# A change to a kernel

A Trainium2 kernel in Tile for eight cores. Each change is traced through the code before it is run; then its result is given, and at the end why.

## The inputs

From the reference program:

~~~python
kernel_name = 'mk_adaln_d1_jaxref_r8_17d791'
~~~

The reference program's inputs, by name, type and shape, before any split over the cores:

~~~text
L0_attn_hidden: bfloat16 [8, 256, 256]
L0_attn_W_pack: bfloat16 [256, 4096]
L0_attn_W_o: bfloat16 [2048, 256]
L0_attn_conv_k: bfloat16 [8, 2]
L0_attn_conv_v: bfloat16 [8, 2]
L0_ffn_w_norm: bfloat16 [256]
L0_ffn_w_router: bfloat16 [256, 32]
L0_ffn_w_gate: bfloat16 [32, 256, 176]
L0_ffn_w_up: bfloat16 [32, 256, 176]
L0_ffn_w_down: bfloat16 [32, 176, 256]
L0_ffn_sw_gate: bfloat16 [256, 704]
L0_ffn_sw_up: bfloat16 [256, 704]
L0_ffn_sw_down: bfloat16 [704, 256]
L0_ffn_w_shared_gate: bfloat16 [256, 1]
L0_c: bfloat16 [8, 256]
L0_wmod: bfloat16 [256, 1536]
~~~

## The kernel

This version passes the check below.

~~~python
import numpy as np
import ml_dtypes
from concourse import mybir
F32 = mybir.dt.float32
BF16 = mybir.dt.bfloat16
FP16 = mybir.dt.float16
F32R = mybir.dt.float32r
ALU = mybir.AluOpType
ACT = mybir.ActivationFunctionType
AX = mybir.AxisListType
GROUP = [list(range(8))]
def input_shard_spec():
    eight = ("core_a", "core_b", "hbm")
    return {
        "L0_attn_hidden": (eight, None, None),
        "L0_c": (eight, None),
        "L0_ffn_w_gate": (eight, None, None),
        "L0_ffn_w_up": (eight, None, None),
        "L0_ffn_w_down": (eight, None, None),
    }
def _tables():
    p = np.arange(128)
    ident = np.eye(128)
    tri = (p[:, None] < p[None, :]).astype(np.float64)
    iota1 = np.broadcast_to(np.arange(1, 129), (128, 128))
    i, j = p[:, None], p[None, :]
    neg = -30000.0
    m0 = np.where(j <= i, 0.0, neg)
    m10 = np.where(j > i, 0.0, neg)
    m11 = np.where(j <= i, 0.0, neg)
    return np.concatenate([ident, tri, iota1, m0, m10, m11], axis=1).astype(np.float16)
def _tables32():
    p = np.arange(128)
    t = np.arange(256)
    inv = 1.0 / 100000.0 ** (np.arange(0, 128, 2, dtype=np.float64) / 128)
    fr = np.outer(inv[p % 64], t)
    cos, sin = np.cos(fr), np.sin(fr)
    return np.concatenate([cos, -sin, sin], axis=1).astype(np.float32)
C_ID, C_TRI, C_IOTA, C_MASK, C_END = 0, 128, 256, 384, 768
SC = 128.0 ** -0.5
def kernel(tc, ins, outs):
    nc = tc.nc
    V, S, G, T = nc.vector, nc.scalar, nc.gpsimd, nc.tensor
    out = outs[0]
    const_dram = nc.inline_tensor(_tables(), name="cst_h")
    rope_dram = nc.inline_tensor(_tables32(), name="cst_rope")
    id32_dram = nc.inline_tensor(np.eye(128, dtype=np.float32), name="cst_id32")
    with tc.sbuf_pool(name="sb", bufs=1) as sb, tc.sbuf_pool(name="wk", bufs=2) as wk, tc.psum_pool(name="ps", bufs=1) as ps:
        def psum(tag, shape=(128, 512), dt=F32):
            return ps.tile(list(shape), dt, tag=tag, bufs={"mm": 2, "s": 3}.get(tag, 1), name="ps_" + tag)
        def mmp():
            return psum("mm")
        x = sb.tile([128, 2, 256], BF16, name="x")
        cT = sb.tile([128, 2], BF16, name="cT")
        wmod = sb.tile([128, 2, 1536], BF16, name="wmod")
        wp = sb.tile([128, 2, 4096], BF16, name="wp", tag="big16")
        cst = sb.tile([128, C_END], FP16, name="cst")
        rope = sb.tile([128, 3, 256], F32, name="rope")
        id32 = sb.tile([128, 128], F32, name="id32")
        wo = sb.tile([128, 16, 256], BF16, name="wo", tag="wo")
        ck32 = sb.tile([128, 4, 2], F32, name="ck32")
        cv32 = sb.tile([128, 8, 2], F32, name="cv32")
        wnorm = sb.tile([128, 256], BF16, name="wnorm")
        wn_c = sb.tile([128, 2], BF16, name="wn_c")
        wr_b = sb.tile([128, 2, 33], BF16, name="wr_b")
        swg = sb.tile([128, 2, 704], BF16, name="swg")
        swu = sb.tile([128, 2, 704], BF16, name="swu")
        swd = sb.tile([128, 6, 256], BF16, name="swd")
        wg = sb.tile([128, 2, 4, 176], BF16, name="wg")
        wu = sb.tile([128, 2, 4, 176], BF16, name="wu")
        wd0 = sb.tile([128, 4, 256], BF16, name="wd0")
        wd1 = sb.tile([48, 4, 256], BF16, name="wd1")
        D = nc.sync.dma_start
        E = nc.scalar.dma_start
        hid = ins["L0_attn_hidden"]
        wm_d = ins["L0_wmod"].rearrange("(k p) n -> p k n", p=128)
        wp_d = ins["L0_attn_W_pack"].rearrange("(k p) n -> p k n", p=128)
        def load_w(q, lo, hi):
            q(out=wp[:, :, lo:hi], in_=wp_d[:, :, lo:hi])
        D(out=x[:], in_=hid[0].rearrange("(c p) h -> p c h", p=128))
        E(out=cT[:], in_=ins["L0_c"][0].rearrange("(k p) -> p k", p=128))
        E(out=wmod[:, :, 0:512], in_=wm_d[:, :, 0:512])
        load_w(D, 2048, 2560)
        load_w(D, 0, 512)
        D(out=id32[:], in_=id32_dram[:])
        D(out=rope[:], in_=rope_dram[:].rearrange("p (n t) -> p n t", n=3))
        load_w(D, 512, 1024)
        ckd = ins["L0_attn_conv_k"][:]
        for b in range(2):
            G.dma_start(out=ck32[b * 64:(b + 1) * 64], in_=ckd.rearrange("(P b) w -> b P w", b=2)[b].partition_broadcast(64))
        G.dma_start(out=cv32[:], in_=ins["L0_attn_conv_v"][:].partition_broadcast(128))
        load_w(D, 3072, 4096)
        D(out=cst[:], in_=const_dram[:])
        load_w(D, 2560, 3072)
        load_w(D, 1024, 2048)
        D(out=wmod[:, :, 512:1536], in_=wm_d[:, :, 512:1536])
        D(out=wo[:], in_=ins["L0_attn_W_o"].rearrange("(n p) h -> p n h", p=128))
        D(out=wn_c[:], in_=ins["L0_ffn_w_norm"].rearrange("(k p) -> p k", p=128))
        D(out=wnorm[:], in_=ins["L0_ffn_w_norm"][:].partition_broadcast(128))
        D(out=wr_b[:, :, 0:32], in_=ins["L0_ffn_w_router"].rearrange("(k p) e -> p k e", p=128))
        D(out=wr_b[:, :, 32:33], in_=ins["L0_ffn_w_shared_gate"].rearrange("(k p) e -> p k e", p=128))
        D(out=swg[:], in_=ins["L0_ffn_sw_gate"].rearrange("(k p) f -> p k f", p=128))
        D(out=swu[:], in_=ins["L0_ffn_sw_up"].rearrange("(k p) f -> p k f", p=128))
        D(out=swd[:, 0:5], in_=ins["L0_ffn_sw_down"][0:640].rearrange("(k p) h -> p k h", p=128))
        D(out=swd[0:64, 5], in_=ins["L0_ffn_sw_down"][640:704])
        for k in range(2):
            for w, nm in ((wg, "gate"), (wu, "up")):
                D(out=w[:, k], in_=ins["L0_ffn_w_" + nm][:, k * 128:(k + 1) * 128].rearrange("e p f -> p e f"))
        D(out=wd0[:], in_=ins["L0_ffn_w_down"][:, 0:128].rearrange("e p h -> p e h"))
        D(out=wd1[:], in_=ins["L0_ffn_w_down"][:, 128:176].rearrange("e p h -> p e h"))
        ident = cst[:, C_ID:C_ID + 128]
        tri = cst[:, C_TRI:C_TRI + 128]
        iota1 = cst[:, C_IOTA:C_IOTA + 128]
        mask = cst[:, C_MASK:C_MASK + 384]
        xn = sb.tile([128, 2, 256], BF16, name="xn")
        xall = sb.tile([128, 8, 2, 256], BF16, name="xall")
        wmix = sb.tile([128, 8, 2, 4], BF16, name="wmix")
        wall = sb.tile([128, 8, 2, 4], BF16, name="wall")
        pall0 = sb.tile([128, 8, 256], BF16, name="pall0")
        pall1 = [sb.tile([128, 8, 128], BF16, name="pall1%d" % i) for i in range(2)]
        fin = [sb.tile([128, 256], BF16, name="fin%d" % c) for c in range(2)]
        fall = [sb.tile([128, 8, 256], BF16, name="fall%d" % c) for c in range(2)]
        neghalf = sb.tile([128, 2], F32, name="neghalf")
        G.memset(neghalf[:], -0.5)
        hT = sb.tile([128, 2, 258], F32R, name="hT")
        zero2 = sb.tile([128, 2, 2], F32, name="zero2")
        G.memset(zero2[:], 0.0)
        G.tensor_copy(hT[:, :, 0:2], zero2[:])
        rotk = [sb.tile([128, 2, 257], F32, name="rotk%d" % P, tag="rotk%d" % P) for P in range(2)]
        for P in range(2):
            G.memset(rotk[P][:, :, 0:1], 0.0)
        def ln_stats(src, nm, eng=None):
            st = wk.tile([128, 2, 6], F32, name="st" + nm)
            mv = sb.tile([128, 2, 2], F32, name="mv" + nm)
            rs = sb.tile([128, 2], F32, name="rs" + nm)
            for c in range(2):
                V.bn_stats(st[:, c], src[:, c])
            for c in range(2):
                V.bn_aggr(mv[:, c], st[:, c])
            ve = wk.tile([128, 2], F32, name="ve" + nm)
            V.tensor_scalar(ve[:], mv[:, :, 1], 1e-5, None, ALU.add)
            G.tensor_tensor(rs[:], ve[:], neghalf[:], ALU.pow)
            return mv, rs
        def mod_cols(n0, n1, nm):
            pm = mmp()
            pm_v = pm[:, 0:3 * (n1 - n0)].rearrange("p (n k) -> p n k", n=n1 - n0)
            for n in range(n0, n1):
                for k in range(2):
                    T.matmul(pm_v[:, n - n0], lhsT=wmod[:, k, n * 128:(n + 1) * 128], rhs=s3[:, k], start=(k == 0), stop=(k == 1))
            m = sb.tile([128, n1 - n0], F32, name=nm)
            V.tensor_reduce(m[:], pm_v, axis=AX.X, op=ALU.add)
            return m
        w6 = [sb.tile([128, 2, 6, 128], F32R, name="w6_%d" % P, tag="w6", bufs=2) for P in range(4)]
        wv0 = [sb.tile([128, 2, 512], F32R, name="wv0_%d" % n, tag="wv0") for n in range(2)]
        wv1 = [sb.tile([128, 2, 512], F32R, name="wv1_%d" % n, tag="wv1") for n in range(2)]
        cosT = rope[:, 0].unsqueeze(1).to_broadcast([128, 2, 256])
        sin2 = rope[:, 1:3]
        qk = [sb.tile([128, 2, 2, 256], F32R, name="q%d" % P, tag="q%d" % (P % 2)) for P in range(4)]
        kc = [sb.tile([128, 2, 256], F32R, name="kcv%d" % P, tag="kc%d" % (P % 2)) for P in range(4)]
        vv = sb.tile([128, 2, 1024], FP16, name="vv", tag="vv")
        def prep_qk(P, cp):
            for k in range(2):
                cp(w6[P][:, k, 0:2].rearrange("p h (b d) -> p b h d", b=2), wp[:, k, 2048 + P * 256:2304 + P * 256].rearrange("p (b h d) -> p b h d", b=2, h=2))
            for k in range(2):
                cp(w6[P][:, k, 2:6].rearrange("p n (b d) -> p b n d", b=2), wp[:, k, P * 512:(P + 1) * 512].rearrange("p (b n d) -> p b n d", b=2, n=4))
        def prep_v(g, eng1):
            n, sl = g // 4, slice((g % 4) * 128, (g % 4 + 1) * 128)
            src = wp[:, :, 3072 + g * 128:3072 + (g + 1) * 128]
            S.activation(wv0[n][:, :, sl], src, ACT.Copy, scale=cv32[:, g, 0:1])
            eng1.tensor_scalar(wv1[n][:, :, sl], src, cv32[:, g, 1:2], None, ALU.mult)
        def tile_mm(P, i):
            pp = mmp()
            for h in range(2):
                for k in range(2):
                    T.matmul(pp[:, h * 256:(h + 1) * 256], lhsT=w6[P][:, k, i * 2 + h], rhs=hT[:, k, 2:258], start=(k == 0), stop=(k == 1))
            return pp
        def tile_rope(P, i, pp, eng):
            pv = pp[:].rearrange("p (h t) -> p h t", h=2)
            m1 = wk.tile([128, 2, 256], F32, name="m1", bufs=3)
            m2 = wk.tile([128, 2, 256], F32, name="m2", bufs=3)
            V.tensor_tensor(m1[:], pv, cosT, ALU.mult)
            V.tensor_tensor(m2[:], pv[:, ::-1], sin2, ALU.mult)
            if i:
                eng.tensor_tensor(qk[P][:, i - 1], m1[:], m2[:], ALU.add)
            else:
                eng.tensor_tensor(rotk[P % 2][:, :, 1:257], m1[:], m2[:], ALU.add)
        kts = {}
        def tap_k(P):
            kts[P] = wk.tile([128, 2, 256], F32, name="kt")
            S.activation(kts[P][:], rotk[P % 2][:, :, 1:257], ACT.Copy, scale=ck32[:, P, 1:2])
        def fin_k(P):
            V.scalar_tensor_tensor(kc[P][:], rotk[P % 2][:, :, 0:256], ck32[:, P, 0:1], kts[P][:], ALU.mult, ALU.add)
        def stage_v(n, c):
            pp = mmp()
            i = 0
            for k in range(2):
                for sh, w in ((1, wv0[n]), (2, wv1[n])):
                    T.matmul(pp[:], lhsT=hT[:, k, sh + c * 128:sh + (c + 1) * 128], rhs=w[:, k], start=(i == 0), stop=(i == 3))
                    i += 1
            S.copy(vv[:, c, n * 512:(n + 1) * 512], pp[:])
        pairs = [(P, a) for P in range(4) for a in range(2)]
        pss, Pm, sm, Pn, PT, pts, oT, ngs = {}, {}, {}, {}, {}, {}, {}, {}
        cnt = [0]
        blocks = ((0, 0, 128, 0, 128), (1, 128, 384, 128, 256))
        def scores(s):
            P, a = pairs[s]
            pss[s] = [psum("s"), psum("s")]
            for c, lo, hi, q0, k1 in blocks:
                for h in range(2):
                    for b in range(2):
                        r = slice(b * 64, (b + 1) * 64)
                        T.matmul(pss[s][b][:, lo:hi], lhsT=qk[P][r, a, h, q0:q0 + 128], rhs=kc[P][r, h, 0:k1], start=(h == 0), stop=(h == 1))
        def softmax(s):
            sm[s] = wk.tile([128, 2, 2], F32, name="sm", bufs=3)
            Pm[s] = wk.tile([128, 2, 384], FP16, name="Pm", bufs=3)
            for b in range(2):
                ng = wk.tile([128, 2], F32, name="ng", bufs=4)
                sx = wk.tile([128, 384], F32, name="sx", bufs=4)
                for c, lo, hi, q0, k1 in blocks:
                    V.tensor_tensor_reduce(sx[:, lo:hi], pss[s][b][:, lo:hi], mask[:, lo:hi], -SC, 3e38, ALU.add, ALU.min, ng[:, c:c + 1])
                for c, lo, hi, q0, k1 in blocks:
                    S.activation(Pm[s][:, b, lo:hi], sx[:, lo:hi], ACT.Exp, bias=ng[:, c:c + 1], scale=-1.0, accum_out=sm[s][:, b, c:c + 1])
        def norm(s):
            rc = wk.tile([128, 2, 2], F32, name="rc", bufs=3)
            V.reciprocal(rc[:], sm[s][:])
            Pn[s] = wk.tile([128, 2, 384], FP16, name="Pn", bufs=3)
            for b, eng in ((0, V), (1, V)):
                for c, lo, hi, q0, k1 in blocks:
                    eng.tensor_scalar(Pn[s][:, b, lo:hi], Pm[s][:, b, lo:hi], rc[:, b, c:c + 1], None, ALU.mult)
        def transp(s):
            pts[s] = psum("pt", (128, 2, 3, 128), FP16)
            for b in range(2):
                for j in range(3):
                    T.transpose(pts[s][:, b, j], Pn[s][:, b, j * 128:(j + 1) * 128], ident)
        def pt_copy(s):
            PT[s] = wk.tile([128, 2, 3, 128], FP16, name="PT", bufs=2)
            S.copy(PT[s][:], pts[s][:])
        def pvmm(s):
            P, a = pairs[s]
            po = psum("o")
            for b in range(2):
                g = 2 * P + b
                o = po[:, b * 256:(b + 1) * 256]
                T.matmul(o, lhsT=vv[:, 0, g * 128:(g + 1) * 128], rhs=PT[s][:, b, 0:2].rearrange("p j q -> p (j q)"), start=True, stop=False)
                T.matmul(o[:, 128:256], lhsT=vv[:, 1, g * 128:(g + 1) * 128], rhs=PT[s][:, b, 2], start=False, stop=True)
            oT[s] = wk.tile([128, 2, 256], FP16, name="oT", bufs=3)
            S.copy(oT[s][:], po[:].rearrange("p (b t) -> p b t", b=2))
        def wo_mm(s):
            P, a = pairs[s]
            for b in range(2):
                for c in range(2):
                    T.matmul(pav[:, c], lhsT=oT[s][:, b, c * 128:(c + 1) * 128], rhs=wo[:, 4 * P + 2 * b + a], start=(cnt[0] == 0), stop=(cnt[0] == 31), skip_group_check=True)
                    cnt[0] += 1
        with tc.manual_schedule():
            th = sb.tile([128, 2], F32, name="th")
            sil = sb.tile([128, 2], F32, name="sil")
            s3 = sb.tile([128, 2, 3], BF16, name="s3")
            r1 = sb.tile([128, 2], F32, name="r1")
            r2 = sb.tile([128, 2], F32, name="r2")
            hn = sb.tile([128, 2, 256], F32, name="hn", tag="hn")
            S.activation(th[:], cT[:], ACT.Tanh, scale=0.5)
            mv1, rs1 = ln_stats(x, "1")
            V.tensor_scalar(th[:], th[:], 0.5, 0.5, ALU.mult, ALU.add)
            V.tensor_tensor(sil[:], th[:], cT[:], ALU.mult)
            V.tensor_copy(s3[:, :, 0], sil[:])
            V.tensor_tensor(r1[:], sil[:], s3[:, :, 0], ALU.subtract)
            V.tensor_copy(s3[:, :, 1], r1[:])
            V.tensor_tensor(r2[:], r1[:], s3[:, :, 1], ALU.subtract)
            V.tensor_copy(s3[:, :, 2], r2[:])
            for c in range(2):
                V.tensor_scalar(hn[:, c], x[:, c], mv1[:, c, 0:1], rs1[:, c:c + 1], ALU.subtract, ALU.mult)
            mod = mod_cols(0, 4, "mod")
            ca1 = sb.tile([128, 2], F32, name="ca1")
            V.tensor_scalar(ca1[:], mod[:, 2:4], 1.0, None, ALU.add)
            prep_qk(0, V.tensor_copy)
            for k in range(2):
                pt = psum("s", (128, 256), F32)
                for c in range(2):
                    T.transpose(pt[:, c * 128:(c + 1) * 128], hn[:, c, k * 128:(k + 1) * 128], id32[:])
                S.activation(hT[:, k, 2:258], pt[:], ACT.Identity, bias=mod[:, k:k + 1], scale=ca1[:, k:k + 1])
            identb = sb.tile([128, 128], BF16, name="identb")
            ones = sb.tile([128, 128], BF16, name="ones")
            G.memset(ones[:], 1.0)
            iotaT = sb.tile([128, 2048], FP16, name="iotaT")
            G.iota(iotaT[:], pattern=[[1, 2048]], base=0, channel_multiplier=0, allow_small_or_imprecise_dtypes=True)
            ext = sb.tile([128, 16, 6], BF16, name="ext")
            G.iota(ext[:, :, 0:1], pattern=[[0, 16], [0, 1]], base=0, channel_multiplier=1, allow_small_or_imprecise_dtypes=True)
            G.iota(ext[:, :, 1:2], pattern=[[1, 16], [0, 1]], base=0, channel_multiplier=0, allow_small_or_imprecise_dtypes=True)
            rst = sb.tile([128, 4, 16], F32, name="rst")
            G.memset(rst[:], 1.0)
            G.memset(rst[:, :, 0:1], 0.0)
            prep_qk(1, S.copy)
            pps = [tile_mm(0, 0), tile_mm(0, 1)]
            tile_rope(0, 0, pps[0], V)
            tile_rope(0, 1, pps[1], G)
            tap_k(0)
            pps.append(tile_mm(0, 2))
            fin_k(0)
            tile_rope(0, 2, pps[2], G)
            scores(0)
            for g in range(4):
                prep_v(g, V)
            pat = psum("acc")
            pav = pat[:].rearrange("p (c h) -> p c h", c=2)
            extra = {0: [(1, 0), (1, 1)], 1: [(1, 2), (2, 0)], 2: [(2, 1)], 3: [(2, 2), (3, 0)], 4: [(3, 1)], 5: [(3, 2)]}
            for s in range(9):
                tl = [(P, i, tile_mm(P, i)) for P, i in extra.get(s, [])]
                if s < 8:
                    softmax(s)
                if s >= 1:
                    norm(s - 1)
                    transp(s - 1)
                    pt_copy(s - 1)
                for P in range(1, 4):
                    if (P, 0) in extra.get(s - 1, []):
                        fin_k(P)
                if s < 7:
                    scores(s + 1)
                for P, i, pp in tl:
                    tile_rope(P, i, pp, G)
                if s == 0:
                    prep_qk(2, G.tensor_copy)
                    stage_v(0, 0)
                    stage_v(0, 1)
                if s == 2:
                    prep_qk(3, G.tensor_copy)
                if s == 5:
                    G.tensor_copy(identb[:], ident)
                if s >= 1:
                    pvmm(s - 1)
                for P, i, pp in tl:
                    if i == 0:
                        tap_k(P)
                if s == 1:
                    for g in range(4, 8):
                        prep_v(g, G)
                if s == 4:
                    stage_v(1, 0)
                    stage_v(1, 1)
                if s >= 2:
                    wo_mm(s - 2)
                if s == 1:
                    md2 = mod_cols(4, 12, "md2")
                    sgn = sb.tile([128, 2, 2], F32, name="sgn")
                    gcl = sb.tile([128, 2, 2], F32, name="gcl")
                    gv = md2[:].rearrange("p (u w) -> p u w", u=4)[:, ::3]
                    V.tensor_scalar(sgn[:], gv, 0.0, 2.0, ALU.is_ge, ALU.mult)
                    V.scalar_tensor_tensor(gcl[:], sgn[:], -1.0, gv, ALU.add, ALU.mult)
                    V.tensor_scalar(gcl[:], gcl[:], 0.25, None, ALU.max)
                    V.scalar_tensor_tensor(gv, sgn[:], -1.0, gcl[:], ALU.add, ALU.mult)
                    V.tensor_scalar(md2[:, 4:6], md2[:, 4:6], 1.0, None, ALU.add)
                    modb = sb.tile([128, 8, 128], F32, name="modb")
                if 2 <= s < 6:
                    pp = mmp()
                    for i in range(2):
                        bc = wk.tile([128, 128], F32, name="bc", bufs=3)
                        m = 2 * (s - 2) + i
                        G.tensor_copy(bc[:], md2[:, m:m + 1].to_broadcast([128, 128]))
                        T.matmul(pp[:, i * 128:(i + 1) * 128], lhsT=bc[:], rhs=id32[:], start=True, stop=True)
                    S.copy(modb[:, 2 * (s - 2):2 * (s - 1)].rearrange("p n q -> p (n q)"), pp[:, 0:256])
                if s == 6:
                    wr = sb.tile([128, 2, 33], F32, name="wr")
                    wn32 = sb.tile([128, 2], F32, name="wn32")
                    G.tensor_copy(wn32[:], wn_c[:])
                    for k in range(2):
                        G.tensor_scalar(wr[:, k], wr_b[:, k], wn32[:, k:k + 1], None, ALU.mult)
            wo_mm(7)
        gab = [modb[:, o:o + 2].rearrange("p n q -> p (n q)") for o in (0, 6)]
        sbb = modb[:, 2:4].rearrange("p n q -> p (n q)")
        cb1 = modb[:, 4:6].rearrange("p n q -> p (n q)")
        x1 = sb.tile([128, 2, 256], F32, name="x1", tag="kc0")
        h2 = sb.tile([128, 2, 256], F32, name="h2", tag="kc1")
        pre = sb.tile([128, 2, 256], F32, name="pre", tag="rotk1")
        xT = sb.tile([128, 2, 256], F32, name="xT", tag="rotk0")
        xTb = sb.tile([128, 2, 256], BF16, name="xTb")
        sact = sb.tile([128, 6, 256], BF16, name="sact", tag="q0")
        bT = sb.tile([128, 2, 512], BF16, name="bT", tag="q1")
        y = sb.tile([128, 4, 256], BF16, name="y", tag="vv")
        oht = sb.tile([128, 4, 2048], BF16, name="oht", tag="big16")
        part0 = sb.tile([128, 8, 256], BF16, name="part0", tag="wo")
        part1 = [sb.tile([128, 8, 128], BF16, name="part1%d" % i) for i in range(2)]
        a0 = sb.tile([128, 4, 128], BF16, name="a0")
        a1 = sb.tile([48, 4, 128], BF16, name="a1")
        def small(shape, nm, dt=F32):
            return sb.tile(shape, dt, name=nm)
        st2, mv2, ve2 = small([128, 2, 6], "st2"), small([128, 2, 2], "mv2"), small([128, 2], "ve2")
        rs2, ss, rq = small([128, 2], "rs2"), small([128, 2], "ss"), small([128, 2], "rq")
        lg, m8 = small([128, 2, 33], "lg"), small([128, 2, 8], "m8")
        nm, se, rse = small([128, 2], "nm"), small([128, 2], "se"), small([128, 2], "rse")
        ex, pr, sg = small([128, 2, 32], "ex"), small([128, 2, 32], "pr"), small([128, 2], "sg")
        mk, cum, cx = small([128, 4, 16], "mk", BF16), small([128, 4, 16], "cum"), small([128, 4, 16], "cx", BF16)
        val, nval = small([128, 4, 16], "val"), small([128, 4, 16], "nval")
        es, tok = small([128, 4, 6], "es"), small([128, 4], "tok")
        def fl(ap):
            return ap.rearrange("p e j -> p (e j)")
        with tc.collective(replica_groups=GROUP, shared_outs=[xall[:], wall[:], pall0[:], pall1[0][:], pall1[1][:], fall[0][:], fall[1][:]], sems=8) as cc, tc.manual_schedule():
            sem = cc.sems
            t2 = []
            for c in range(2):
                t1 = wk.tile([128, 256], F32, name="t1", tag="m1", bufs=3)
                V.tensor_tensor(t1[:], pav[:, c], gab[0], ALU.mult)
                V.tensor_tensor(x1[:, c], t1[:], x[:, c], ALU.add)
                V.bn_stats(st2[:, c], x1[:, c])
                V.bn_aggr(mv2[:, c], st2[:, c])
                V.tensor_scalar(ve2[:, c:c + 1], mv2[:, c, 1:2], 1e-5, None, ALU.add)
                G.tensor_tensor(rs2[:, c:c + 1], ve2[:, c:c + 1], neghalf[:, 0:1], ALU.pow)
                t2.append(wk.tile([128, 256], F32, name="t2", tag="m2", bufs=3))
                V.scalar_tensor_tensor(t2[c][:], x1[:, c], mv2[:, c, 0:1], cb1, ALU.subtract, ALU.mult)
            ptx = psum("s")
            ptv = ptx[:].rearrange("p (k t) -> p k t", k=2)
            for c in range(2):
                V.scalar_tensor_tensor(h2[:, c], t2[c][:], rs2[:, c:c + 1], sbb, ALU.mult, ALU.add)
                sq = wk.tile([128, 256], F32, name="sq", tag="kt", bufs=2)
                S.activation(sq[:], h2[:, c], ACT.Square, accum_out=ss[:, c:c + 1])
                for k in range(2):
                    T.transpose(ptv[:, k, c * 128:(c + 1) * 128], h2[:, c, k * 128:(k + 1) * 128], id32[:])
            for c in range(2):
                V.tensor_scalar(ss[:, c:c + 1], ss[:, c:c + 1], 1.0 / 256, 1e-6, ALU.mult, ALU.add)
                G.tensor_tensor(rq[:, c:c + 1], ss[:, c:c + 1], neghalf[:, 0:1], ALU.pow)
            S.copy(xT[:, 0], ptv[:, 0])
            V.tensor_copy(xT[:, 1], ptv[:, 1])
            for c in range(2):
                V.scalar_tensor_tensor(xn[:, c], h2[:, c], rq[:, c:c + 1], wnorm[:], ALU.mult, ALU.mult)
            inc = cc.remote_dma_broadcast_einops(xall[:], xn[:], remote_sem=sem[0], repeat="R p c h -> S p R c h")
            pl = psum("o", (128, 2, 33), F32)
            for c in range(2):
                for k in range(2):
                    T.matmul(pl[:, c], lhsT=xT[:, k, c * 128:(c + 1) * 128], rhs=wr[:, k], start=(k == 0), stop=(k == 1))
            for c in range(2):
                V.tensor_scalar(lg[:, c], pl[:, c], rq[:, c:c + 1], None, ALU.mult)
                V.max(m8[:, c], lg[:, c, 0:32])
                V.tensor_scalar(nm[:, c:c + 1], m8[:, c, 0:1], -1.0, None, ALU.mult)
                S.activation(ex[:, c], lg[:, c, 0:32], ACT.Exp, bias=nm[:, c:c + 1], accum_out=se[:, c:c + 1])
            for c in range(2):
                V.reciprocal(rse[:, c:c + 1], se[:, c:c + 1])
                V.tensor_scalar(pr[:, c], ex[:, c], rse[:, c:c + 1], 1e-30, ALU.mult, ALU.max)
                V.scalar_tensor_tensor(wmix[:, :, c], lg[:, c, 0:32].rearrange("p (s e) -> p s e", s=8), m8[:, c, 3:4], pr[:, c].rearrange("p (s e) -> p s e", s=8), ALU.is_ge, ALU.mult)
            incw = cc.remote_dma_broadcast_einops(wall[:], wmix[:], remote_sem=sem[1], rearrange="R p S c e -> S p R c e")
            ptb = psum("pt", (128, 2, 256), BF16)
            for k in range(2):
                for c in range(2):
                    T.transpose(ptb[:, k, c * 128:(c + 1) * 128], xn[:, c, k * 128:(k + 1) * 128], identb[:])
            S.copy(xTb[:], ptb[:])
            S.activation(sg[:], lg[:, :, 32], ACT.Tanh, scale=0.5)
            def shared_gu(f):
                n = 128 if f < 5 else 64
                pp = mmp()
                for i, w in ((0, swg), (1, swu)):
                    for k in range(2):
                        T.matmul(pp[0:n, i * 256:(i + 1) * 256], lhsT=w[:, k, f * 128:f * 128 + n], rhs=xTb[:, k], start=(k == 0), stop=(k == 1))
                sl = wk.tile([128, 256], F32, name="sl", tag="m1", bufs=3)
                S.activation(sl[0:n], pp[0:n, 0:256], ACT.Silu)
                V.tensor_tensor(sact[0:n, f], sl[0:n], pp[0:n, 256:512], ALU.mult)
            for f in range(3):
                shared_gu(f)
            cc.wait_inc(sem[1], incw, acquire=[wall[:]])
            V.tensor_scalar(mk[:], wall[:].rearrange("p r c e -> p e (r c)"), 0.0, None, ALU.is_gt)
            V.tensor_tensor_scan(fl(cum[:]), fl(rst[:]), fl(mk[:]), 0.0, ALU.mult, ALU.add)
            V.tensor_tensor(cx[:], cum[:], mk[:], ALU.subtract)
            G.tensor_copy(ext[:, :, 2:6], wall[:].rearrange("p r c e -> p (r c) e"))
            pp = psum("o", (128, 64), F32)
            T.matmul(pp[:], lhsT=tri, rhs=fl(mk[:]), start=True, stop=False)
            T.matmul(pp[:], lhsT=ones[:], rhs=fl(cx[:]), start=False, stop=True)
            V.scalar_tensor_tensor(fl(val[:]), pp[:], 1.0, fl(mk[:]), ALU.add, ALU.mult)
            V.tensor_scalar(nval[:], val[:], -1.0, None, ALU.mult)
            cc.wait_inc(sem[0], inc, acquire=[xall[:]])
            xv = xall[:].rearrange("p r c h -> p (r c) h")
            pd = [psum("s"), psum("s")]
            pes = psum("acc", (128, 4, 6), F32)
            for j in range(16):
                oh = wk.tile([128, 4, 128], BF16, name="oh", bufs=6)
                for e in range(4):
                    if e < 3 or j == 0:
                        V.tensor_scalar(oh[:, e], iota1, val[:, e, j:j + 1], None, ALU.is_equal)
                    elif j % 2:
                        G.tensor_scalar(oh[:, e], iota1, val[:, e, j:j + 1], None, ALU.is_equal)
                    else:
                        ab = wk.tile([128, 128], F32, name="ab", tag="bc", bufs=3)
                        S.activation(ab[:], iota1, ACT.Abs, bias=nval[:, e, j:j + 1])
                        S.activation(oh[:, e], ab[:], ACT.Relu, bias=1.0, scale=-1.0)
                for k in range(2):
                    T.matmul(pd[k][:], lhsT=xv[:, j, k * 128:(k + 1) * 128], rhs=oh[:].rearrange("p e s -> p (e s)"), start=(j == 0), stop=(j == 15))
                for e in range(4):
                    T.matmul(pes[:, e], lhsT=oh[:, e], rhs=ext[:, j], start=(j == 0 and e == 0), stop=(j == 15 and e == 3), skip_group_check=True)
            S.copy(bT[:, 0], pd[0][:])
            V.tensor_copy(bT[:, 1], pd[1][:])
            V.tensor_copy(es[:], pes[:])
            V.scalar_tensor_tensor(tok[:], es[:, :, 1], 128.0, es[:, :, 0], ALU.mult, ALU.add)
            def one_hot_t(e):
                V.tensor_scalar(oht[:, e], iotaT[:], tok[:, e:e + 1], None, ALU.is_equal)
            shared_gu(3)
            for ep in range(2):
                for n, o, dst in ((128, 0, a0), (48, 128, a1)):
                    pg = psum("s")
                    pgv = pg[:].rearrange("p (w e s) -> p w e s", w=2, e=2)
                    for e2 in range(2):
                        e = 2 * ep + e2
                        for wi, w in ((0, wg), (1, wu)):
                            for k in range(2):
                                T.matmul(pgv[0:n, wi, e2], lhsT=w[:, k, e, o:o + n], rhs=bT[:, k, e * 128:(e + 1) * 128], start=(k == 0), stop=(k == 1))
                    sl = wk.tile([128, 256], F32, name="sl2", tag="m2", bufs=3)
                    S.activation(sl[0:n], pg[0:n, 0:256], ACT.Silu)
                    V.tensor_tensor(dst[:, 2 * ep:2 * ep + 2].rearrange("p e s -> p (e s)"), sl[0:n], pg[0:n, 256:512], ALU.mult)
                    one_hot_t(2 * ep + (1 if o else 0))
            shared_gu(4)
            for ep in range(2):
                pp = psum("s")
                for e2 in range(2):
                    e = 2 * ep + e2
                    T.matmul(pp[:, e2 * 256:(e2 + 1) * 256], lhsT=a0[:, e], rhs=wd0[:, e], start=True, stop=False)
                    T.matmul(pp[:, e2 * 256:(e2 + 1) * 256], lhsT=a1[:, e], rhs=wd1[:, e], start=False, stop=True)
                S.activation(y[:, 2 * ep], pp[:, 0:256], ACT.Copy, scale=es[:, 2 * ep, 2 + 2 * ep:3 + 2 * ep])
                V.tensor_scalar(y[:, 2 * ep + 1], pp[:, 256:512], es[:, 2 * ep + 1, 3 + 2 * ep:4 + 2 * ep], None, ALU.mult)
            shared_gu(5)
            tags = ["pt", "o", "acc", "s", "s", "s", "mm", "mm"]
            ti = [0]
            def evac(dst, src):
                if ti[0] % 2:
                    S.copy(dst, src)
                else:
                    V.tensor_copy(dst, src)
            def next_bank():
                t = tags[ti[0] % 8]
                ti[0] += 1
                return psum(t)
            for r0 in range(0, 8, 2):
                pp = next_bank()
                for r in range(2):
                    j = (r0 + r) * 2
                    for e in range(4):
                        T.matmul(pp[:, r * 256:(r + 1) * 256], lhsT=oht[:, e, j * 128:(j + 1) * 128], rhs=y[:, e], start=(e == 0), stop=(e == 3))
                evac(part0[:, r0:r0 + 2].rearrange("p r h -> p (r h)"), pp[:])
            inc0 = cc.remote_dma_broadcast_einops(pall0[:], part0[:], remote_sem=sem[2], rearrange="R p S h -> S p R h")
            inc1 = []
            for q in range(2):
                for r0 in range(0, 8, 4):
                    pp = next_bank()
                    for r in range(4):
                        j = (r0 + r) * 2 + 1
                        for e in range(4):
                            T.matmul(pp[:, r * 128:(r + 1) * 128], lhsT=oht[:, e, j * 128:(j + 1) * 128], rhs=y[:, e, q * 128:(q + 1) * 128], start=(e == 0), stop=(e == 3))
                    evac(part1[q][:, r0:r0 + 4].rearrange("p r h -> p (r h)"), pp[:])
                inc1.append(cc.remote_dma_broadcast_einops(pall1[q][:], part1[q][:], remote_sem=sem[3 + q], rearrange="R p S h -> S p R h"))
            V.tensor_scalar(sg[:], sg[:], 0.5, 0.5, ALU.mult, ALU.add)
            for c in range(2):
                pp = next_bank()
                for f in range(6):
                    n = 128 if f < 5 else 64
                    T.matmul(pp[:, 0:256], lhsT=sact[0:n, f, c * 128:(c + 1) * 128], rhs=swd[0:n, f], start=(f == 0), stop=(f == 5))
                V.scalar_tensor_tensor(pre[:, c], pp[:, 0:256], sg[:, c:c + 1], h2[:, c], ALU.mult, ALU.add)
                V.tensor_tensor(pre[:, c], pre[:, c], gab[1], ALU.mult)
                V.tensor_tensor(pre[:, c], pre[:, c], x1[:, c], ALU.add)
            def finish(c, lo, hi, src):
                pp = next_bank()
                for r in range(8):
                    T.matmul(pp[:, 0:hi - lo], lhsT=identb[:], rhs=src[:, r], start=(r == 0), stop=(r == 7))
                t3 = wk.tile([128, 256], F32, name="t3", tag="m1", bufs=3)
                V.tensor_tensor(t3[:, lo:hi], pp[:, 0:hi - lo], gab[1][:, lo:hi], ALU.mult)
                V.tensor_tensor(fin[c][:, lo:hi], t3[:, lo:hi], pre[:, c, lo:hi], ALU.add)
            def gather(c, q):
                incf = cc.remote_dma_broadcast_einops(fall[c][:], fin[c][:], remote_sem=sem[5 + c], repeat="R p h -> S p R h")
                cc.wait_inc(sem[5 + c], incf, acquire=[fall[c][:]])
                q(out=out[:, c * 128:(c + 1) * 128].rearrange("r p h -> p r h"), in_=fall[c][:])
            cc.wait_inc(sem[2], inc0, acquire=[pall0[:]])
            finish(0, 0, 256, pall0)
            gather(0, D)
            for q in range(2):
                cc.wait_inc(sem[3 + q], inc1[q], acquire=[pall1[q][:]])
                finish(1, q * 128, (q + 1) * 128, pall1[q])
            gather(1, D)
~~~

## The check

Each version is built for the chip and then run in the instruction-level simulator with its race detector on. The run must end, and the outputs must be finite and agree with the reference within bounds. A version can fail by a data race, a semaphore race, a deadlock, NaN or inf, wrong values, a read of memory that it has not written, or a refusal by the build. The simulator fills memory that was never written with NaN and refuses most reads of bytes that still belong to an earlier tile. Tile gives a tile its slot at its first write; tiles of one tag take their slots in the order in which the code first writes them, while other ready work may be reordered; a deadlock over slots is found when the kernel is built.

## Change 1, to the kernel above

~~~diff
--- before.py
+++ after.py
@@ -123,6 +123,12 @@
         neghalf = sb.tile([128, 2], F32, name="neghalf")
         G.memset(neghalf[:], -0.5)
         hT = sb.tile([128, 2, 258], F32R, name="hT")
+        wrm = sb.tile([128, 512], BF16, name="wrm")
+        V.memset(wrm[:], 0.0)
+        wos = sb.tile([128, 16, 256], FP16, name="wos")
+        def warm(ps_ap, n):
+            for _ in range(n):
+                T.matmul(ps_ap, lhsT=wrm[:, 0:128], rhs=wrm[:, 0:ps_ap.shape[-1]], start=True, stop=True, skip_group_check=True)
         zero2 = sb.tile([128, 2, 2], F32, name="zero2")
         G.memset(zero2[:], 0.0)
         G.tensor_copy(hT[:, :, 0:2], zero2[:])
@@ -137,9 +143,7 @@
                 V.bn_stats(st[:, c], src[:, c])
             for c in range(2):
                 V.bn_aggr(mv[:, c], st[:, c])
-            ve = wk.tile([128, 2], F32, name="ve" + nm)
-            V.tensor_scalar(ve[:], mv[:, :, 1], 1e-5, None, ALU.add)
-            G.tensor_tensor(rs[:], ve[:], neghalf[:], ALU.pow)
+            G.tensor_scalar(rs[:], mv[:, :, 1], 1e-5, -0.5, ALU.add, ALU.pow)
             return mv, rs
         def mod_cols(n0, n1, nm):
             pm = mmp()
@@ -200,7 +204,6 @@
             S.copy(vv[:, c, n * 512:(n + 1) * 512], pp[:])
         pairs = [(P, a) for P in range(4) for a in range(2)]
         pss, Pm, sm, Pn, PT, pts, oT, ngs = {}, {}, {}, {}, {}, {}, {}, {}
-        cnt = [0]
         blocks = ((0, 0, 128, 0, 128), (1, 128, 384, 128, 256))
         def scores(s):
             P, a = pairs[s]
@@ -238,6 +241,7 @@
         def pvmm(s):
             P, a = pairs[s]
             po = psum("o")
+            warm(po[:], 2)
             for b in range(2):
                 g = 2 * P + b
                 o = po[:, b * 256:(b + 1) * 256]
@@ -249,8 +253,12 @@
             P, a = pairs[s]
             for b in range(2):
                 for c in range(2):
-                    T.matmul(pav[:, c], lhsT=oT[s][:, b, c * 128:(c + 1) * 128], rhs=wo[:, 4 * P + 2 * b + a], start=(cnt[0] == 0), stop=(cnt[0] == 31), skip_group_check=True)
-                    cnt[0] += 1
+                    T.matmul(pav[:, c], lhsT=oT[s][:, b, c * 128:(c + 1) * 128], rhs=wos[:, 4 * P + 2 * b + a], start=False, stop=(s == 7 and b == 1 and c == 1), skip_group_check=True)
+        def scale_wo(s):
+            P, a = pairs[s]
+            for b in range(2):
+                n = 4 * P + 2 * b + a
+                G.tensor_tensor(wos[:, n], wo[:, n], modb[:, 0:2].rearrange("p n q -> p (n q)"), ALU.mult)
         with tc.manual_schedule():
             th = sb.tile([128, 2], F32, name="th")
             sil = sb.tile([128, 2], F32, name="sil")
@@ -258,6 +266,7 @@
             r1 = sb.tile([128, 2], F32, name="r1")
             r2 = sb.tile([128, 2], F32, name="r2")
             hn = sb.tile([128, 2, 256], F32, name="hn", tag="hn")
+            warm(psum("o")[:], 7)
             S.activation(th[:], cT[:], ACT.Tanh, scale=0.5)
             mv1, rs1 = ln_stats(x, "1")
             V.tensor_scalar(th[:], th[:], 0.5, 0.5, ALU.mult, ALU.add)
@@ -302,6 +311,18 @@
                 prep_v(g, V)
             pat = psum("acc")
             pav = pat[:].rearrange("p (c h) -> p c h", c=2)
+            md2 = mod_cols(4, 12, "md2")
+            sgn = sb.tile([128, 2, 2], F32, name="sgn")
+            gcl = sb.tile([128, 2, 2], F32, name="gcl")
+            gv = md2[:].rearrange("p (u w) -> p u w", u=4)[:, ::3]
+            modb = sb.tile([128, 8, 128], F32, name="modb")
+            def mod_rows(i):
+                pp = mmp()
+                for m in range(2):
+                    bc = wk.tile([128, 128], F32, name="bc", bufs=3)
+                    G.tensor_copy(bc[:], md2[:, 2 * i + m:2 * i + m + 1].to_broadcast([128, 128]))
+                    T.matmul(pp[:, m * 128:(m + 1) * 128], lhsT=bc[:], rhs=id32[:], start=True, stop=True)
+                S.copy(modb[:, 2 * i:2 * i + 2].rearrange("p n q -> p (n q)"), pp[:, 0:256])
             extra = {0: [(1, 0), (1, 1)], 1: [(1, 2), (2, 0)], 2: [(2, 1)], 3: [(2, 2), (3, 0)], 4: [(3, 1)], 5: [(3, 2)]}
             for s in range(9):
                 tl = [(P, i, tile_mm(P, i)) for P, i in extra.get(s, [])]
@@ -319,45 +340,36 @@
                 for P, i, pp in tl:
                     tile_rope(P, i, pp, G)
                 if s == 0:
+                    V.tensor_scalar(sgn[:], gv, 0.0, 2.0, ALU.is_ge, ALU.mult)
+                    V.scalar_tensor_tensor(gcl[:], sgn[:], -1.0, gv, ALU.add, ALU.mult)
+                    V.tensor_scalar(gcl[:], gcl[:], 0.25, None, ALU.max)
+                    V.scalar_tensor_tensor(gv, sgn[:], -1.0, gcl[:], ALU.add, ALU.mult)
+                    V.tensor_scalar(md2[:, 4:6], md2[:, 4:6], 1.0, None, ALU.add)
+                    G.tensor_copy(identb[:], ident)
                     prep_qk(2, G.tensor_copy)
                     stage_v(0, 0)
                     stage_v(0, 1)
                 if s == 2:
                     prep_qk(3, G.tensor_copy)
-                if s == 5:
-                    G.tensor_copy(identb[:], ident)
                 if s >= 1:
                     pvmm(s - 1)
                 for P, i, pp in tl:
                     if i == 0:
                         tap_k(P)
-                if s == 1:
-                    for g in range(4, 8):
-                        prep_v(g, G)
+                if 1 <= s <= 4:
+                    mod_rows((0, 1, 2, 3)[s - 1])
+                if 0 <= s <= 3:
+                    prep_v(4 + s, G)
+                if s >= 1:
+                    scale_wo(s - 1)
                 if s == 4:
                     stage_v(1, 0)
                     stage_v(1, 1)
+                if s == 1:
+                    for c in range(2):
+                        T.matmul(pav[:, c], lhsT=identb[:], rhs=x[:, c], start=(c == 0), stop=False, skip_group_check=True)
                 if s >= 2:
                     wo_mm(s - 2)
-                if s == 1:
-                    md2 = mod_cols(4, 12, "md2")
-                    sgn = sb.tile([128, 2, 2], F32, name="sgn")
-                    gcl = sb.tile([128, 2, 2], F32, name="gcl")
-                    gv = md2[:].rearrange("p (u w) -> p u w", u=4)[:, ::3]
-                    V.tensor_scalar(sgn[:], gv, 0.0, 2.0, ALU.is_ge, ALU.mult)
-                    V.scalar_tensor_tensor(gcl[:], sgn[:], -1.0, gv, ALU.add, ALU.mult)
-                    V.tensor_scalar(gcl[:], gcl[:], 0.25, None, ALU.max)
-                    V.scalar_tensor_tensor(gv, sgn[:], -1.0, gcl[:], ALU.add, ALU.mult)
-                    V.tensor_scalar(md2[:, 4:6], md2[:, 4:6], 1.0, None, ALU.add)
-                    modb = sb.tile([128, 8, 128], F32, name="modb")
-                if 2 <= s < 6:
-                    pp = mmp()
-                    for i in range(2):
-                        bc = wk.tile([128, 128], F32, name="bc", bufs=3)
-                        m = 2 * (s - 2) + i
-                        G.tensor_copy(bc[:], md2[:, m:m + 1].to_broadcast([128, 128]))
-                        T.matmul(pp[:, i * 128:(i + 1) * 128], lhsT=bc[:], rhs=id32[:], start=True, stop=True)
-                    S.copy(modb[:, 2 * (s - 2):2 * (s - 1)].rearrange("p n q -> p (n q)"), pp[:, 0:256])
                 if s == 6:
                     wr = sb.tile([128, 2, 33], F32, name="wr")
                     wn32 = sb.tile([128, 2], F32, name="wn32")
@@ -396,29 +408,26 @@
         with tc.collective(replica_groups=GROUP, shared_outs=[xall[:], wall[:], pall0[:], pall1[0][:], pall1[1][:], fall[0][:], fall[1][:]], sems=8) as cc, tc.manual_schedule():
             sem = cc.sems
             t2 = []
-            for c in range(2):
-                t1 = wk.tile([128, 256], F32, name="t1", tag="m1", bufs=3)
-                V.tensor_tensor(t1[:], pav[:, c], gab[0], ALU.mult)
-                V.tensor_tensor(x1[:, c], t1[:], x[:, c], ALU.add)
-                V.bn_stats(st2[:, c], x1[:, c])
-                V.bn_aggr(mv2[:, c], st2[:, c])
-                V.tensor_scalar(ve2[:, c:c + 1], mv2[:, c, 1:2], 1e-5, None, ALU.add)
-                G.tensor_tensor(rs2[:, c:c + 1], ve2[:, c:c + 1], neghalf[:, 0:1], ALU.pow)
-                t2.append(wk.tile([128, 256], F32, name="t2", tag="m2", bufs=3))
-                V.scalar_tensor_tensor(t2[c][:], x1[:, c], mv2[:, c, 0:1], cb1, ALU.subtract, ALU.mult)
             ptx = psum("s")
             ptv = ptx[:].rearrange("p (k t) -> p k t", k=2)
+            warm(ptx[:], 6)
+            for c in range(2):
+                V.bn_stats(st2[:, c], pav[:, c])
+                V.bn_aggr(mv2[:, c], st2[:, c])
+                G.tensor_scalar(rs2[:, c:c + 1], mv2[:, c, 1:2], 1e-5, -0.5, ALU.add, ALU.pow)
+            for c in range(2):
+                t2.append(wk.tile([128, 256], F32, name="t2", tag="m2", bufs=3))
+                V.scalar_tensor_tensor(t2[c][:], pav[:, c], mv2[:, c, 0:1], cb1, ALU.subtract, ALU.mult)
             for c in range(2):
                 V.scalar_tensor_tensor(h2[:, c], t2[c][:], rs2[:, c:c + 1], sbb, ALU.mult, ALU.add)
                 sq = wk.tile([128, 256], F32, name="sq", tag="kt", bufs=2)
-                S.activation(sq[:], h2[:, c], ACT.Square, accum_out=ss[:, c:c + 1])
+                S.activation(sq[:], h2[:, c], ACT.Square, scale=1.0 / 16, accum_out=ss[:, c:c + 1])
+                G.tensor_scalar(rq[:, c:c + 1], ss[:, c:c + 1], 1e-6, -0.5, ALU.add, ALU.pow)
                 for k in range(2):
                     T.transpose(ptv[:, k, c * 128:(c + 1) * 128], h2[:, c, k * 128:(k + 1) * 128], id32[:])
-            for c in range(2):
-                V.tensor_scalar(ss[:, c:c + 1], ss[:, c:c + 1], 1.0 / 256, 1e-6, ALU.mult, ALU.add)
-                G.tensor_tensor(rq[:, c:c + 1], ss[:, c:c + 1], neghalf[:, 0:1], ALU.pow)
+            warm(psum("pt")[:], 2)
+            V.tensor_copy(xT[:, 1], ptv[:, 1])
             S.copy(xT[:, 0], ptv[:, 0])
-            V.tensor_copy(xT[:, 1], ptv[:, 1])
             for c in range(2):
                 V.scalar_tensor_tensor(xn[:, c], h2[:, c], rq[:, c:c + 1], wnorm[:], ALU.mult, ALU.mult)
             inc = cc.remote_dma_broadcast_einops(xall[:], xn[:], remote_sem=sem[0], repeat="R p c h -> S p R c h")
@@ -427,32 +436,41 @@
                 for k in range(2):
                     T.matmul(pl[:, c], lhsT=xT[:, k, c * 128:(c + 1) * 128], rhs=wr[:, k], start=(k == 0), stop=(k == 1))
             for c in range(2):
-                V.tensor_scalar(lg[:, c], pl[:, c], rq[:, c:c + 1], None, ALU.mult)
-                V.max(m8[:, c], lg[:, c, 0:32])
-                V.tensor_scalar(nm[:, c:c + 1], m8[:, c, 0:1], -1.0, None, ALU.mult)
-                S.activation(ex[:, c], lg[:, c, 0:32], ACT.Exp, bias=nm[:, c:c + 1], accum_out=se[:, c:c + 1])
-            for c in range(2):
-                V.reciprocal(rse[:, c:c + 1], se[:, c:c + 1])
+                V.max(m8[:, c], pl[:, c, 0:32])
+            V.scalar_tensor_tensor(nm[:], m8[:, :, 0], -1.0, rq[:], ALU.mult, ALU.mult)
+            for c in range(2):
+                S.activation(ex[:, c], pl[:, c, 0:32], ACT.Exp, bias=nm[:, c:c + 1], scale=rq[:, c:c + 1], accum_out=se[:, c:c + 1])
+            V.tensor_tensor(lg[:, :, 32], pl[:, :, 32], rq[:], ALU.mult)
+            V.reciprocal(rse[:], se[:])
+            for c in range(2):
                 V.tensor_scalar(pr[:, c], ex[:, c], rse[:, c:c + 1], 1e-30, ALU.mult, ALU.max)
-                V.scalar_tensor_tensor(wmix[:, :, c], lg[:, c, 0:32].rearrange("p (s e) -> p s e", s=8), m8[:, c, 3:4], pr[:, c].rearrange("p (s e) -> p s e", s=8), ALU.is_ge, ALU.mult)
+                V.scalar_tensor_tensor(wmix[:, :, c], pl[:, c, 0:32].rearrange("p (s e) -> p s e", s=8), m8[:, c, 3:4], pr[:, c].rearrange("p (s e) -> p s e", s=8), ALU.is_ge, ALU.mult)
             incw = cc.remote_dma_broadcast_einops(wall[:], wmix[:], remote_sem=sem[1], rearrange="R p S c e -> S p R c e")
+            for c in range(2):
+                V.tensor_copy(x1[:, c], pav[:, c])
             ptb = psum("pt", (128, 2, 256), BF16)
             for k in range(2):
                 for c in range(2):
                     T.transpose(ptb[:, k, c * 128:(c + 1) * 128], xn[:, c, k * 128:(k + 1) * 128], identb[:])
             S.copy(xTb[:], ptb[:])
             S.activation(sg[:], lg[:, :, 32], ACT.Tanh, scale=0.5)
-            def shared_gu(f):
+            shp = {}
+            def shared_gu(f, bank="mm"):
                 n = 128 if f < 5 else 64
-                pp = mmp()
+                pp = psum(bank)
                 for i, w in ((0, swg), (1, swu)):
                     for k in range(2):
                         T.matmul(pp[0:n, i * 256:(i + 1) * 256], lhsT=w[:, k, f * 128:f * 128 + n], rhs=xTb[:, k], start=(k == 0), stop=(k == 1))
                 sl = wk.tile([128, 256], F32, name="sl", tag="m1", bufs=3)
                 S.activation(sl[0:n], pp[0:n, 0:256], ACT.Silu)
+                shp[f] = (n, sl, pp)
+            def shared_mul(f):
+                n, sl, pp = shp[f]
                 V.tensor_tensor(sact[0:n, f], sl[0:n], pp[0:n, 256:512], ALU.mult)
-            for f in range(3):
+            for f in range(2):
                 shared_gu(f)
+            shared_gu(2, "s")
+            shared_mul(0)
             cc.wait_inc(sem[1], incw, acquire=[wall[:]])
             V.tensor_scalar(mk[:], wall[:].rearrange("p r c e -> p e (r c)"), 0.0, None, ALU.is_gt)
             V.tensor_tensor_scan(fl(cum[:]), fl(rst[:]), fl(mk[:]), 0.0, ALU.mult, ALU.add)
@@ -463,6 +481,7 @@
             T.matmul(pp[:], lhsT=ones[:], rhs=fl(cx[:]), start=False, stop=True)
             V.scalar_tensor_tensor(fl(val[:]), pp[:], 1.0, fl(mk[:]), ALU.add, ALU.mult)
             V.tensor_scalar(nval[:], val[:], -1.0, None, ALU.mult)
+            shared_mul(1)
             cc.wait_inc(sem[0], inc, acquire=[xall[:]])
             xv = xall[:].rearrange("p r c h -> p (r c) h")
             pd = [psum("s"), psum("s")]
@@ -478,6 +497,8 @@
                         ab = wk.tile([128, 128], F32, name="ab", tag="bc", bufs=3)
                         S.activation(ab[:], iota1, ACT.Abs, bias=nval[:, e, j:j + 1])
                         S.activation(oh[:, e], ab[:], ACT.Relu, bias=1.0, scale=-1.0)
+                if j == 2:
+                    shared_mul(2)
                 for k in range(2):
                     T.matmul(pd[k][:], lhsT=xv[:, j, k * 128:(k + 1) * 128], rhs=oh[:].rearrange("p e s -> p (e s)"), start=(j == 0), stop=(j == 15))
                 for e in range(4):
@@ -488,6 +509,9 @@
             V.scalar_tensor_tensor(tok[:], es[:, :, 1], 128.0, es[:, :, 0], ALU.mult, ALU.add)
             def one_hot_t(e):
                 V.tensor_scalar(oht[:, e], iotaT[:], tok[:, e:e + 1], None, ALU.is_equal)
+            for c in range(2):
+                G.tensor_tensor(pre[:, c], h2[:, c], gab[1], ALU.mult)
+                G.tensor_tensor(pre[:, c], pre[:, c], x1[:, c], ALU.add)
             shared_gu(3)
             for ep in range(2):
                 for n, o, dst in ((128, 0, a0), (48, 128, a1)):
@@ -502,6 +526,7 @@
                     S.activation(sl[0:n], pg[0:n, 0:256], ACT.Silu)
                     V.tensor_tensor(dst[:, 2 * ep:2 * ep + 2].rearrange("p e s -> p (e s)"), sl[0:n], pg[0:n, 256:512], ALU.mult)
                     one_hot_t(2 * ep + (1 if o else 0))
+            shared_mul(3)
             shared_gu(4)
             for ep in range(2):
                 pp = psum("s")
@@ -511,7 +536,17 @@
                     T.matmul(pp[:, e2 * 256:(e2 + 1) * 256], lhsT=a1[:, e], rhs=wd1[:, e], start=False, stop=True)
                 S.activation(y[:, 2 * ep], pp[:, 0:256], ACT.Copy, scale=es[:, 2 * ep, 2 + 2 * ep:3 + 2 * ep])
                 V.tensor_scalar(y[:, 2 * ep + 1], pp[:, 256:512], es[:, 2 * ep + 1, 3 + 2 * ep:4 + 2 * ep], None, ALU.mult)
+            shared_mul(4)
             shared_gu(5)
+            shared_mul(5)
+            shs = sb.tile([128, 2, 256], BF16, name="shs")
+            V.tensor_scalar(sg[:], sg[:], 0.5, 0.5, ALU.mult, ALU.add)
+            def shared_down(c, bank):
+                pp = psum(bank)
+                for f in range(6):
+                    n = 128 if f < 5 else 64
+                    T.matmul(pp[:, 0:256], lhsT=sact[0:n, f, c * 128:(c + 1) * 128], rhs=swd[0:n, f], start=(f == 0), stop=(f == 5))
+                S.activation(shs[:, c], pp[:, 0:256], ACT.Copy, scale=sg[:, c:c + 1])
             tags = ["pt", "o", "acc", "s", "s", "s", "mm", "mm"]
             ti = [0]
             def evac(dst, src):
@@ -532,6 +567,8 @@
                 evac(part0[:, r0:r0 + 2].rearrange("p r h -> p (r h)"), pp[:])
             inc0 = cc.remote_dma_broadcast_einops(pall0[:], part0[:], remote_sem=sem[2], rearrange="R p S h -> S p R h")
             inc1 = []
+            shared_down(0, "mm")
+            shared_down(1, "mm")
             for q in range(2):
                 for r0 in range(0, 8, 4):
                     pp = next_bank()
@@ -541,19 +578,11 @@
                             T.matmul(pp[:, r * 128:(r + 1) * 128], lhsT=oht[:, e, j * 128:(j + 1) * 128], rhs=y[:, e, q * 128:(q + 1) * 128], start=(e == 0), stop=(e == 3))
                     evac(part1[q][:, r0:r0 + 4].rearrange("p r h -> p (r h)"), pp[:])
                 inc1.append(cc.remote_dma_broadcast_einops(pall1[q][:], part1[q][:], remote_sem=sem[3 + q], rearrange="R p S h -> S p R h"))
-            V.tensor_scalar(sg[:], sg[:], 0.5, 0.5, ALU.mult, ALU.add)
-            for c in range(2):
-                pp = next_bank()
-                for f in range(6):
-                    n = 128 if f < 5 else 64
-                    T.matmul(pp[:, 0:256], lhsT=sact[0:n, f, c * 128:(c + 1) * 128], rhs=swd[0:n, f], start=(f == 0), stop=(f == 5))
-                V.scalar_tensor_tensor(pre[:, c], pp[:, 0:256], sg[:, c:c + 1], h2[:, c], ALU.mult, ALU.add)
-                V.tensor_tensor(pre[:, c], pre[:, c], gab[1], ALU.mult)
-                V.tensor_tensor(pre[:, c], pre[:, c], x1[:, c], ALU.add)
             def finish(c, lo, hi, src):
                 pp = next_bank()
+                T.matmul(pp[:, 0:hi - lo], lhsT=identb[:], rhs=shs[:, c, lo:hi], start=True, stop=False)
                 for r in range(8):
-                    T.matmul(pp[:, 0:hi - lo], lhsT=identb[:], rhs=src[:, r], start=(r == 0), stop=(r == 7))
+                    T.matmul(pp[:, 0:hi - lo], lhsT=identb[:], rhs=src[:, r], start=False, stop=(r == 7))
                 t3 = wk.tile([128, 256], F32, name="t3", tag="m1", bufs=3)
                 V.tensor_tensor(t3[:, lo:hi], pp[:, 0:hi - lo], gab[1][:, lo:hi], ALU.mult)
                 V.tensor_tensor(fin[c][:, lo:hi], t3[:, lo:hi], pre[:, c, lo:hi], ALU.add)
~~~

### Trace

1. Hunks in order.
   - Adds `wrm` (BF16, 1024 B), `wos` (FP16, 8192 B) and `warm`.
   - `ln_stats` replaces add plus tensor pow by one GpSimd `tensor_scalar`.
   - `cnt` goes; `pvmm` warms tag "o"; `wo_mm` reads `wos` with `start=False`; `scale_wo` is new.
   - An early `warm` on "o"; `mod_cols(4, 12)` moves before the loop; `mod_rows` is new; `identb` moves to s==0; `prep_v(4..7)` is spread over s=0..3; an identity matmul of `x` goes into `pav` at s==1.
   - The second norm reads `pav`; warms go on `ptx` ("s") and "pt"; the router reads `pl` in PSUM; `x1` is copied later.
   - `shared_gu` and `shared_mul` are split, f=2 uses "s"; `pre` moves to GpSimd; `shared_down` writes `shs`; `finish` adds `shs` by matmul.

2. Space. Large fixed tiles come to about 147 KB per partition (`wp` 16384, `w6` 12288, `xall` 8192, `fall` 8192, `wo` 8192, the q tags 8192 and so on). The work pool is about 46 KB (`m1` and `m2` 6144 each, `sx` 6144, `oh` 6144, `Pm` and `Pn` 4608 each). With about 10 KB new, the sum is near 203 KB, roughly 198 KiB. The Trainium skill (SBUF) gives about 208 KiB usable, so about 10 KiB remains.

3. Who writes `wrm` before `warm(psum("o")[:], 7)`? `V.memset(wrm[:], 0.0)` fills all 512 columns; `ps_ap.shape[-1]` is 512, so the read is `wrm[:, 0:512]`, a whole bank of F32. This "o" tile has no reader; the next "o" tile, `po` at s=1, waits only for its matmuls.

4. Does `warm(po[:], 2)` upset the PV sums? Warm sets every bit in the bank. Then b=0 starts with `start=True`, which clears the bank's bits and overwrites columns 0:256; its second matmul adds into 128:256. Only then does b=1 start, clear the bits and overwrite 256:512. Nothing accumulates on warm's zeros, and b=0 is finished before b=1 clears.

5. Is `pav` seeded properly, given `wo_mm` never starts? At s==1, c=0 has `start=True`: it clears the 2 KiB bank and writes 0:256. c=1 has `start=False` on clear bits, so it overwrites 256:512 and sets them. `wo_mm(0)` first runs at s=2 and adds. The PSUM page's rule covers exactly this: bits cleared by the first matmul, disjoint columns afterwards. `identb` is written in the s==0 block before the s==1 read. The result is x plus attention, with both matmul operands BF16 in the seed and FP16 in `wo_mm`.

6. Is the gate right and ready? `mod_rows(0)` at s=1 copies md2 columns 0,1 into `modb[:, 0:2]`; `scale_wo(0)` follows it in the same iteration. At s=8 `scale_wo(7)` precedes `wo_mm(6)` and the final `wo_mm(7)`. The index 4P+2b+a over eight pairs and b covers 0..15 and matches `wo_mm`. The clamp on `gv` (columns 0,1,6,7) and the +1 on 4:6 run on Vector at s==0, before the GpSimd reads at s=1. `mod_rows` covers i=0..3 over s=1..4, so all eight rows exist.

7. Tag "wv0" has one slot for n=0 and n=1. Can `prep_v(4)` at s=0 come before `stage_v(0, *)` has read wv0[0]? In the code the s==0 block with both `stage_v` calls precedes `prep_v(4 + s, G)`, so first-write order is kept and the writer waits on the matmuls. `stage_v(1, 0)` at s=4 follows prep 4..7 at s=0..3; `pvmm(4)` at s=5 is the first reader of group 4.

8. Tag "mm" has two slots. Before the loop, `mod_cols` is drained by its `tensor_reduce` straight away. At s=1 the tiles (1,2) and (2,0) are drained by `tile_rope` before `mod_rows(0)` takes a slot; `mod_rows` ends in `S.copy`. At s=4, (3,1) is roped, then `mod_rows(3)`, then two `stage_v` calls each with a copy. The tensor queue waits on GpSimd's `bc`, whose predecessors are rope sums of earlier matmuls; no later matmul is needed, so no cycle appears.

9. Second norm. `bn_stats` and `scalar_tensor_tensor` each take one PSUM tensor input; `cb1` and the scalars are in SBUF. GpSimd reads only `mv2` and `ss`, both in SBUF. `Square` with scale 1/16 sums h²/256, the mean, so (ss + 1e-6)^-0.5 equals the old value. The `x1` copy precedes `pes = psum("acc")`, so `pav` is still live. Warm on `ptx` ends before the four transposes overwrite all 512 columns.

10. Router. Is the top-4 still right on raw logits? `rq` is positive, so order holds, and `m8[:, c, 3:4]` comes from the same `pl` values it is compared with. The exponent is rq·pl − rq·max, as before. `lg` is written only in column 32, and the only remaining read is `lg[:, :, 32]`. ScalarE and VectorE both read the `pl` bank; Tile serializes same-bank access by two engines.

11. Deferred multiplies and slots. f=0,1 hold both "mm" slots, f=2 one of three "s" slots, and three `sl` tiles hold the three "m1" slots. `pd` takes the other two "s" slots at j=0. `shared_mul(2)` comes at j==2 on Vector, needing only its Silu and one-hots from two earlier trips; the `oh` ring of six is not full there. `shared_gu(3)` needs an "m1" and an "mm" slot, freed by `shared_mul(0)`, already issued. The first `pg` can take the slot freed at j==2. Every f from 0 to 5 gets its multiply before `shared_down`.

12. Tail. `next_bank` runs pt, o, acc, s for `part0`; `shared_down` takes "mm" twice and is drained by the ScalarE copy into `shs`; then s, s, mm, mm for `part1`, and pt, o, acc for the three `finish` calls. `sg` becomes 0.5·tanh+0.5 before `shs` uses it. `finish` starts with `shs`, adds eight sources and multiplies by the gate; `pre` holds h2·gate + x1. Together this equals the old (shared·sg + h2)·gate + x1 plus experts·gate. `pall1` is 128 wide, matching hi−lo.

13. Is the new GpSimd `tensor_scalar` with add then pow legal? The old code ran pow on GpSimd with two tensors; the Trainium skill does not say anything about pow with an immediate. The operands are SBUF F32 and the arithmetic is the same. Rounding added by `wos` in FP16 and `shs` in BF16 is of the size of existing casts.

14. Weighing. No ordering or slot fault was met. The riskiest new access is the unstarted accumulation into `pav`, closed by `start=(c == 0)` on the identity matmul at s==1; next is the pow form of step 13. The forecast is a pass.

Verdict before the run: it passes the check (chance of passing: 85 in 100).

### Result

The version was refused by the build.

~~~text
AssertionError: tensor_scalar on nc.gpsimd: op0=add and op1=pow must each be one of bypass, add, subtract, mult, max, min, is_equal, is_gt, is_ge, is_le, is_lt, the Pool engine's TENSOR_SCALAR op set (neuron-cc: NCC_IXCG966 "Instruction engine check failed (Pool)"; a bit-vector op pair is a Vector-engine-only form there, NCC_IBIR766). not_equal and the bit-vector ops run on nc.vector.tensor_scalar; divide, pow, mod and abs_max on neither engine's tensor_scalar
~~~

## Trying a fix

The message refuses `tensor_scalar` on `nc.gpsimd` with op0=add and op1=pow: add is in the Pool engine's printed op set, pow is not. Change 1 wrote that pair at three places: `rs` in `ln_stats`, `rs2`, and `rq`. The build meets `ln_stats(x, "1")` first and stops there, so the other two would be refused next. Step 13 asked about this form but let it pass. The message also rules pow out of the Vector engine's `tensor_scalar`, so changing engine is no cure. The passing kernel raised to -0.5 with `G.tensor_tensor` and `neghalf`. A repair can supply a lone add, which Pool accepts, and then that tensor pow, at all three places. Keeping the adds on GpSimd preserves the change's relief of Vector.

~~~diff
--- before.py
+++ after.py
@@ -144,5 +144,7 @@
             for c in range(2):
                 V.bn_aggr(mv[:, c], st[:, c])
-            G.tensor_scalar(rs[:], mv[:, :, 1], 1e-5, -0.5, ALU.add, ALU.pow)
+            ve = wk.tile([128, 2], F32, name="ve" + nm)
+            G.tensor_scalar(ve[:], mv[:, :, 1], 1e-5, None, ALU.add)
+            G.tensor_tensor(rs[:], ve[:], neghalf[:], ALU.pow)
             return mv, rs
         def mod_cols(n0, n1, nm):
@@ -415,5 +417,6 @@
                 V.bn_stats(st2[:, c], pav[:, c])
                 V.bn_aggr(mv2[:, c], st2[:, c])
-                G.tensor_scalar(rs2[:, c:c + 1], mv2[:, c, 1:2], 1e-5, -0.5, ALU.add, ALU.pow)
+                G.tensor_scalar(ve2[:, c:c + 1], mv2[:, c, 1:2], 1e-5, None, ALU.add)
+                G.tensor_tensor(rs2[:, c:c + 1], ve2[:, c:c + 1], neghalf[:, 0:1], ALU.pow)
             for c in range(2):
                 t2.append(wk.tile([128, 256], F32, name="t2", tag="m2", bufs=3))
@@ -423,5 +426,6 @@
                 sq = wk.tile([128, 256], F32, name="sq", tag="kt", bufs=2)
                 S.activation(sq[:], h2[:, c], ACT.Square, scale=1.0 / 16, accum_out=ss[:, c:c + 1])
-                G.tensor_scalar(rq[:, c:c + 1], ss[:, c:c + 1], 1e-6, -0.5, ALU.add, ALU.pow)
+                G.tensor_scalar(ss[:, c:c + 1], ss[:, c:c + 1], 1e-6, None, ALU.add)
+                G.tensor_tensor(rq[:, c:c + 1], ss[:, c:c + 1], neghalf[:, 0:1], ALU.pow)
                 for k in range(2):
                     T.transpose(ptv[:, k, c * 128:(c + 1) * 128], h2[:, c, k * 128:(k + 1) * 128], id32[:])
~~~

Each refused pair becomes a lone add, which is in the printed Pool set, and a `G.tensor_tensor` pow that the passing kernel already used. `ve2` is still allocated and `ve` costs a few bytes, so space hardly moves. `ss` already holds the mean through scale 1/16, so only 1e-6 is added. The refusal came early in the build, so a later fault in the reordered slots, or a routing flip from `wos` in FP16, could still show; neither was found, and a pass is likelier. Chance of passing: 82 in 100.

The patched version passed the check.

The run confirms that the three split sites build and that the rest of change 1 passes the check with them; the patched version was not run on a chip. The patch cures the fault for the check. It gives up the single-instruction form, at a cost of five more GpSimd instructions, and keeps the adds off Vector. No hunk was tested alone, so the need for each rests on the rule in the message.

## Why change 1 failed

The deciding rule comes from the build's message: every op of a `tensor_scalar` must belong to the op set of the engine that runs it, and pow is in the set of neither engine. Before the change, these lines were protected by their form: each power was a `G.tensor_tensor` with `neghalf` as its exponent, and each `tensor_scalar` in front of it held only add, or mult and add. The patched version keeps the values: (variance + epsilon)^-0.5 for `rs` and `rs2`, and (mean square + epsilon)^-0.5 for `rq`.

On a chip. The build refuses this version, so no program exists and nothing reaches a chip.

The trace in hindsight. Step 13 reached the right line and asked the right question, then let "the arithmetic is the same" stand as an answer. Equal arithmetic says nothing about which ops an instruction accepts. The printed code held a strong hint: the passing kernel spent an extra Vector instruction and a constant tile `neghalf` on such powers, though for the two variances one two-op `tensor_scalar` would have been shorter, and no `tensor_scalar` in it uses pow. Step 14 then ranked this place second and forecast a pass.

Step 11 is right that `shared_gu(3)` takes the "mm" and "m1" slots of f=0, which `shared_mul(0)` frees. Its words that `shared_mul(2)` needs "one-hots from two earlier trips" are inexact: that multiply reads only `sl` and `pp`, and in Vector's code order it stands behind the one-hots of three trips, j=0 to j=2. Step 2's conclusion that the tiles fit held: the patched version built with the same large tiles.

To carry over. When a change writes a new `tensor_scalar`, gives one another op or moves one to another engine, check that each op belongs to that instruction's set on that engine: by the message, pow is in neither GpSimd's nor Vector's.
